# A change to a kernel

A Trainium2 kernel in raw Bass. Each change is traced through the code before it is run; then its result is given, and at the end why.

## The inputs

From the reference program:

~~~python
kernel_name = 'mk_lm_tower_d1_tok_ids1024_r4_6ead93'
~~~

The reference program's inputs, by name, type and shape:

~~~text
x: int32 [4, 1024]
L0_tok_emb_table: float32 [2000, 256]
L0_tok_Wq: float32 [4, 256, 64]
L0_tok_bq: float32 [4, 64]
L0_tok_Wk: float32 [4, 256, 64]
L0_tok_bk: float32 [4, 64]
L0_tok_Wv: float32 [4, 256, 64]
L0_tok_bv: float32 [4, 64]
L0_tok_Wf: float32 [256, 256]
L0_tok_bf: float32 [256]
L0_attn_Wq: float32 [256, 1024]
L0_attn_Wkv: float32 [256, 2048]
L0_attn_Wout: float32 [1024, 256]
L0_attn_b_out: float32 [256]
L0_attn_pos_emb: float32 [64, 64]
L0_ffn_router_w: float32 [8, 256]
L0_ffn_w1: float32 [8, 256, 1024]
L0_ffn_w2: float32 [8, 1024, 256]
~~~

## The kernel

This version passes the check below. Parts that the changes do not touch are left out, as marked.

~~~python
from contextlib import ExitStack
import concourse.bass as bass
from concourse import mybir
F32 = mybir.dt.float32
I32 = mybir.dt.int32
U32 = mybir.dt.uint32
ALU = mybir.AluOpType
ACT = mybir.ActivationFunctionType
AX = mybir.AxisListType.X
ds = bass.ds
P = 128
B, S, D = 4, 1024, 256
R = B * S
T = S // P
NT = R // P
KC = D // P
HB = 512
H1, DH = 4, 64
H2 = 16
NPAIR = B * H2 // 2
EPS = 1e-5
TMAX = DH
E, FF, TOPK = 8, 1024, 2
NR = R * TOPK
FC = FF // P
class Count:
    def __init__(self, eng, sem, base=0):
        self.eng, self.sem, self.base, self.n = eng, sem, base, 0
    def inc(self, instruction):
        self.n += 1
        instruction.then_inc(self.sem, 1)
    def link(self, instruction):
        self.inc(instruction)
        self.eng.wait_ge(self.sem, self.base + self.n)
# ... lines 35 to 38 left out
        last = nc.vector.bn_stats(stats[:, i, :], x[:, i, :])
# ... lines 40 to 42 left out
        last = nc.vector.bn_aggr(mv[:, i, :], stats[:, i, :])
# ... lines 44 to 46 left out
        last = nc.vector.tensor_scalar(out[:, i, :], x[:, i, :], mv[:, i, 0:1], rstd[:, i:i + 1],
                                       ALU.subtract, ALU.mult)
    inc_last(last)
def token_stage(nc, keep, ids, emb, pos, wq, bq, wk, bk, wv, bv, wf, bf, b_out):
    with ExitStack() as ctx:
        def sb(name, shape, dt=F32):
            return ctx.enter_context(nc.sbuf_tensor(name, shape, dt))
        def sem(name):
            return ctx.enter_context(nc.semaphore(name))
        rows, hT = keep.rows, keep.hT
# ... lines 57 to 66 left out
        v = sb("v1", [P, T, D])
# ... lines 68 to 82 left out
        s_zz, s_var, s_root, s_c = sem("zn_ready"), sem("var_ready"), sem("root_ready"), sem("dve_chain1")
# ... lines 84 to 98 left out
        block = ctx.enter_context(nc.Block())
# ... lines 100 to 116 left out
        def _(pool):
            pool.wait_ge(s_ids, 16)
            for b in range(B):
                for t in range(b * T, (b + 1) * T):
                    pool.indirect_dma_start(rows[:, t, :], None, emb,
                                            bass.IndirectOffsetOnAxis(ap=ids_sb[:, t:t + 1], axis=0)).then_inc(s_gather, 16)
                pool.wait_ge(s_gather, 16 * (b + 1) * T)
                pool.sem_inc(s_batch, 1)
# ... lines 125 to 232 left out
        def _(pe):
            pe.wait_ge(s_w, n_w)
            with pe.Fori(0, B) as b:
# ... lines 236 to 311 left out
                for j, (name, g, h, who) in enumerate(jobs):
                    if name == "zT":
                        transposes(j, z, g, h)
                    elif name == "ff":
                        if g == 0:
                            pe.wait_ge(s_xT, b * n_act + 2 * KC + 8 + 2 * KC)
# ... lines 318 to 329 left out
PER, RISE = 5, 2
BLOCKS = (TMAX // RISE)
TAIL = BLOCKS * PER
BODY = S - TAIL
def hinge_blocks():
    out = []
    l = 1
    while True:
        a0 = next((a for a in range(BLOCKS) if 0.61 * PER * (a + 1) + 0.3 > RISE * a + l), BLOCKS)
        a1 = (TMAX - 1 - l) // RISE
        if a0 > a1:
            return out
        out.append((l, a0, a1 + 1))
# ... lines 343 to 349 stand in the diff
RING = 4
NBANK = 6
SLOTS = 4
# ... lines 353 to 361 left out
def cope_stage(nc, keep, a, saved):
    with ExitStack() as ctx:
        def sb(name, shape, dt=F32):
            return ctx.enter_context(nc.sbuf_tensor(name, shape, dt))
        def sem(name):
            return ctx.enter_context(nc.semaphore(name))
        rows, hT, ident = keep.rows, keep.hT, keep.ident
        w_in = sb("w_in", [P, 3, KC, P])
        wout = [sb(f"wout{s}", [P, D]) for s in range(SLOTS)]
        pos = sb("pos2", [P, TMAX])
        zero, lack = sb("zero", [P, 1]), sb("lack", [P, 1])
        found = sb("found", [P, 3])
# ... lines 374 to 384 stand in the diff
        relu = [sb(f"relu{i}", [P, T * PER * max(a1 - a0 for l, a0, a1 in HINGES[i::N_RELU])]) for i in range(N_RELU)]
        pieces = sb("pieces", [P, T, TAIL])
# ... lines 387 to 390 left out
        ent = [sb(f"ent{i}", [P, T, TMAX]) for i in range(2)]
        slope, bend = sb("slope", [P, T, TMAX]), sb("bend", [P, T, TMAX])
# ... lines 393 to 397 left out
        pv = ctx.enter_context(nc.psum_tensor("pv", [P, S], F32))
        s_const, s_w = sem("consts_in"), sem("pair_weights_in")
        s_wo, s_prep = sem("output_weights_in"), sem("entries_prepared")
        s_set, s_ones = sem("memsets_done"), sem("ones_set")
        s_fa, s_fd = sem("bank_full_for_act"), sem("bank_full_for_dve")
        s_ra, s_rd = sem("bank_read_by_act"), sem("bank_read_by_dve")
        s_zero = sem("shift_row_zeroed")
# ... lines 405 to 411 stand in the diff
            return [("tail", s, i, "act") for i in range(3)] + [("ent", s, 0, "act")]
        def pair_jobs(s):
# ... lines 414 to 418 left out
        def slot_plan(s):
            nxt, nnxt = (s + 1) % SLOTS, (s + 2) % SLOTS
            plan = [[("row", s, h, "act") for h in range(2)] + [("tt", s, i, "act") for i in range(2)]
                    + [("body", nxt, i, "dve") for i in body_jobs(0)]]
            for m in range(1, GROUPS):
# ... lines 424 to 437 stand in the diff
        pro_plan = [[j for js in pair_jobs(0) for j in js] + tail_jobs(0)]
        pro_plan += [[("body", 0, i, "dve") for i in body_jobs(m)] for m in range(GROUPS)]
# ... lines 440 to 443 left out
        pro = [j for g in pro_plan for j in g]
        turn = [j for p in body_plan for g in p for j in g if is_job(j)]
        pad = -len(turn) % NBANK
        index = {}
        counts = {"act": 0, "dve": 0}
        last_of_bank = {}
        info = {}
# ... lines 451 to 462 left out
        n_turn = place("turn", turn, 0)
        assert [j[3] for j in pro[-NBANK:]] == [j[3] for j in turn[-NBANK:]]
        class Place:
            def __init__(self, eng, part, it):
                self.eng, self.part, self.it = eng, part, it
            def at(self, who, n, part=None):
                part = part or self.part
                if part == "pro":
                    return n
                return n_pro[who] + self.it * n_turn[who] + n
# ... lines 473 to 479 stand in the diff
            b, _, before = w.job(j)
            if before is None and w.part == "pro":
                return bank[b]
            part, prev = before
            who, n = prev[3], info[before][1]
            if part == w.part:
                w.eng.wait_ge(s_ra if who == "act" else s_rd, w.at(who, n))
            else:
                total = (n_pro if part == "pro" else n_turn)[who]
                w.eng.wait_ge(s_ra if who == "act" else s_rd, w.at(who, n - total))
            return bank[b]
        def pe_need(w, part, j):
            who, n = j[3], info[(part, j)][1]
            w.eng.wait_ge(s_ra if who == "act" else s_rd, w.at(who, n, part))
        def pe_job(w, j, b_of):
            kind, s, i, who = j
            ps = pe_take(w, j)
# ... lines 497 to 521 left out
            elif kind == "tt":
                part, half = divmod(i, 2)
                c0, c1 = (0, P) if part == 0 else (P, TAIL)
                for n in range(4):
                    last = nc.tensor.transpose(ps[0:c1 - c0, n * P:(n + 1) * P], f[s % 2][:, 4 * half + n, c0:c1], ident[:, :])
            elif kind == "sT":
                m, h = divmod(i, 2)
# ... lines 529 to 539 stand in the diff
        def pair_place(it, s):
            if s < 2:
                n = it * 2 + 1
# ... lines 543 to 546 left out
        def _(pe):
            pe.wait_ge(s_const, 16 * 3)
            pe.wait_ge(s_set, N_SET2)
# ... lines 550 to 557 left out
            with pe.Fori(0, NPAIR // 2) as it:
                w = Place(pe, "turn", it)
                for s in range(SLOTS):
# ... lines 561 to 573 stand in the diff
                                w.head(s_m, s, 1, 1)
                            if j[0] == "tt" and j[2] == 0:
                                w.head(s_xt, s, 1, 1)
                            if j[0] == "sT" and j[2] == 2:
                                pe_need(w, "turn", ("row", s, 1, "act"))
                            if j[0] == "pq" and j[2] == 0:
                                pe.wait_ge(s_w, it * (2 * 48) + 48 * (2 + s // 2))
                            if j[0] == "tail" and j[2] == 0:
                                if s % 2 == 0:
# ... lines 583 to 590 stand in the diff
        def act_read(w, j):
            b, n, _ = w.job(j)
            w.eng.wait_ge(s_fa, w.at("act", n))
            return bank[b]
        def act_job(w, j):
            kind, s, i, _ = j
            ps = act_read(w, j)
            half = slice(i % 2 * HB, (i % 2 + 1) * HB)
            if kind in ("pq", "pk"):
                dst, scale = (q, 1.0) if kind == "pq" else (k, DH ** -0.5)
                for e in range(2):
                    last = nc.scalar.activation(dst[s + e][0:DH, half], ps[e * DH:(e + 1) * DH, :], ACT.Copy, scale=scale)
            elif kind == "pv":
# ... lines 604 to 610 stand in the diff
                src = ps[:, 0:(t1 - t0) * TAIL].rearrange("p (t c) -> p t c", t=t1 - t0)
                nc.scalar.activation(gate[:, t0:t1, :], src, ACT.Tanh, scale=0.5)
                last = nc.scalar.activation(f[s % 2][:, t0:t1, :], src, ACT.Copy)
# ... lines 614 to 621 left out
                    last = nc.scalar.activation(ex[1][0:TAIL - P, half], ps[0:TAIL - P, :], ACT.Copy)
            elif kind == "sT":
                m = i // 2
# ... lines 625 to 631 stand in the diff
        N_DVE = len(OWN)
        def buffer_free(w, s, n):
            p, before = n - N_RELU, 0
# ... lines 635 to 645 left out
        def act_hinges(w, s, m):
            for n in groups_of_hinges(m):
                l, a0, a1 = HINGES[n]
                if n == 0:
                    w.head(s_p, s, 1, 1)
                buffer_free(w, s, n)
                cols = (a1 - a0) * PER
                nc.scalar.activation(relu[n % N_RELU][:, 0:T * cols].rearrange("p (t c) -> p t c", t=T),
                                     above[:, :, a0 * PER:a1 * PER], ACT.Relu, bias=keep.minus[:, l:l + 1]).then_inc(s_relu, 1)
        def act_check(w, s):
# ... lines 656 to 658 left out
            w.head(s_seen, s, 3, 1)
            nc.scalar.activation(gate[:, :, :], over[:, :, :], ACT.Relu, accum_out=breach[:, s % 2, 1:2]).then_inc(s_seen, 1)
# ... lines 661 to 666 stand in the diff
                last = nc.scalar.activation(f[s % 2][:, t, :], f[s % 2][:, t, :], ACT.Exp, bias=nmax[s % 2][:, t:t + 1])
            last.then_inc(s_xt, 1)
        @block.scalar
        def _(act):
            act.wait_ge(s_set, N_SET2)
# ... lines 672 to 684 left out
            with act.Fori(0, NPAIR // 2) as it:
                w = Place(act, "turn", it)
                for s in range(SLOTS):
                    for gi, g in enumerate(body_plan[s]):
# ... lines 689 to 711 stand in the diff
        def low_of(tab, a0, a1, l):
            first = RISE * a0 + l
            return tab[:, :, first:RISE * (a1 - 1) + l + 1:RISE].rearrange("p t (a o) -> p t a o", o=1)\
                .to_broadcast([P, T, a1 - a0, PER])
        def blocks(ap, a0, a1):
            return ap[:, :, a0 * PER:a1 * PER].rearrange("p t (a r) -> p t a r", r=PER)
# ... lines 718 to 725 stand in the diff
                                                  carry[:, :, :].rearrange("p t c -> p (t c)"),
                                                  gate[:, :, :].rearrange("p t c -> p (t c)"), 0.0, ALU.mult, ALU.add))
                nc.vector.scalar_tensor_tensor(above[:, :, :], above[:, :, :], 0.5,
                                               table[:, 0:1, :].to_broadcast([P, T, TAIL]), ALU.mult, ALU.add).then_inc(s_p, 1)
            else:
                w.head(s_p, s, 1, 1)
                w.head(s_prep, s, 3, 3)
                link(nc.vector.tensor_tensor(blocks(gate, 0, BLOCKS), blocks(above, 0, BLOCKS), low_of(slope, 0, BLOCKS, 0), ALU.mult))
# ... lines 734 to 746 stand in the diff
                cols = (a1 - a0) * PER
                w.head(s_relu, s, len(HINGES), n + 1)
                line = relu[n % N_RELU][:, 0:T * cols]
                by_block = line.rearrange("p (t a r) -> p t a r", t=T, r=PER)
                if n not in OWN:
                    nc.vector.tensor_tensor(by_block if n else blocks(pieces, a0, a1), by_block,
                                            low_of(bend, a0, a1, l), ALU.mult).then_inc(s_part, 1)
                else:
                    link(nc.vector.tensor_tensor(by_block, by_block, low_of(bend, a0, a1, l), ALU.mult))
                    nc.vector.tensor_tensor(f[s % 2][:, :, a0 * PER:a1 * PER], f[s % 2][:, :, a0 * PER:a1 * PER],
                                            line.rearrange("p (t c) -> p t c", t=T), ALU.add).then_inc(s_dadd, 1)
                    w.head(s_dadd, s, N_DVE, OWN.index(n) + 1)
        def dve_full(w, j):
            b, n, _ = w.job(j)
            w.eng.wait_ge(s_fd, w.at("dve", n))
            return bank[b]
        def dve_job(w, j, rows_at=None):
            kind, s, i, _ = j
            ps = dve_full(w, j)
# ... lines 766 to 775 left out
            last.then_inc(s_rd, 1)
        def dve_last(w, s, link):
# ... lines 778 to 783 left out
            w.eng.wait_ge(s_rd, w.at("dve", w.job(("body", s % SLOTS, 2 * T - 1, "dve"))[1]))
# ... lines 785 to 788 left out
            nc.vector.tensor_tensor(shift[e][:, :], ent[e][:, :, TMAX - 1], bm[:, :], ALU.subtract).then_inc(s_m, 1)
        N_LAST = 6
        per_head = N_FIRST + N_DVE + N_LAST
        @block.vector
        def _(dve):
# ... lines 794 to 811 stand in the diff
            w = Place(dve, "pro", 0)
            chain = Count(dve, s_c)
            for gi, g in enumerate(pro_plan):
                if gi:
# ... lines 816 to 837 stand in the diff
                            dve_last(w, s + 1, chain.link)
                    if s == 0:
                        dve.wait_ge(s_saved, 16)
# ... lines 841 to 846 stand in the diff
            nc.vector.tensor_reduce(keep.excess[:, :], found[:, :], AX, ALU.max).then_inc(s_rev, 1)
            dve.wait_ge(s_rev, 1)
        @block.gpsimd
# ... lines 850 to 856 stand in the diff
                                        ALU.subtract).then_inc(s_prep, 1)
                w.head(s_prep, s, 3, 1)
# ... lines 859 to 861 left out
                nc.gpsimd.tensor_tensor(blocks(f[e], 0, BLOCKS), blocks(f[e], 0, BLOCKS), low_of(ent[e], 0, BLOCKS, 0),
                                        ALU.add).then_inc(s_prep, 1)
            def pool_hinges(w, s):
                w.head(s_p, s, 1, 1)
                if w.part == "turn":
# ... lines 867 to 886 stand in the diff
                w = Place(pool, "turn", it)
                for s in range(SLOTS):
# ... lines 889 to 894 stand in the diff
        def weights_used(s):
            if s == 2:
# ... lines 897 to 899 left out
        def _(sp):
            sp.dma_start(saved.rearrange("(t p) d -> p t d", p=P), rows[:, :, :]).then_inc(s_saved, 16)
            sp.dma_start(pos[0:DH, :], a["L0_attn_pos_emb"]).then_inc(s_const, 16)
            sp.dma_start(table[:, :, :].rearrange("p a c -> p (a c)"), a["tables"].rearrange("a c -> (a c)").partition_broadcast(P)).then_inc(s_const, 16)
# ... lines 904 to 906 left out
            def pair_weights(col):
                for x, src, c in ((0, wq_r, col), (1, wkv_r, col), (2, wkv_r, col + H2 * DH)):
# ... lines 909 to 915 stand in the diff
                w = Place(sp, "turn", it)
                for s in (0, 2):
                    _, hp = pair_place(it, s)
                    col, odd = sp.snap(hp * P), sp.snap(hp * P + DH)
                    sp.wait_ge(s_ra, w.at("act", weights_used(s)))
                    pair_weights(col)
# ... lines 922 to 930 stand in the diff
        low = ctx.enter_context(nc.sbuf_tensor("lowest", [1, 2], F32))
        s_line, s_low, s_is, s_flag = (ctx.enter_context(nc.semaphore(x)) for x in
                                       ("breach_in_line", "lowest_found", "breach_judged", "flag_set"))
        block = ctx.enter_context(nc.Block())
        @block.tensor
        def _(pe):
            nc.tensor.matmul(line[:, :], keep.excess[:, :], keep.ident[:, :], start=True, stop=True).then_inc(s_line, 1)
        @block.vector
        def _(dve):
            dve.wait_ge(s_line, 1)
            nc.vector.tensor_reduce(low[:, 0:1], line[:, :], AX, ALU.max).then_inc(s_low, 1)
            dve.wait_ge(s_low, 1)
            nc.vector.tensor_scalar(low[:, 1:2], low[:, 0:1], 0.0, None, ALU.is_gt).then_inc(s_is, 1)
            dve.wait_ge(s_is, 1)
            nc.vector.tensor_copy(keep.flag[:, :], low[:, 1:2]).then_inc(s_flag, 1)
            dve.wait_ge(s_flag, 1)
def general_cope_stage(nc, keep, a, saved):
    with ExitStack() as ctx:
        def sb(name, shape, dt=F32):
            return ctx.enter_context(nc.sbuf_tensor(name, shape, dt))
        def sem(name):
            return ctx.enter_context(nc.semaphore(name))
        rows, hT, ident = keep.rows, keep.hT, keep.ident
        w_in, wout = sb("gw_in", [P, 3, KC, P]), sb("gwout", [P, D])
# ... lines 955 to 957 left out
        qt, ent, slope = sb("gqt", [DH, P]), sb("gent", [P, TMAX]), sb("gslope", [P, TMAX])
        gate, p, f, part, ones = (sb(n, [P, S]) for n in ("ggate", "gp", "gf", "gpart", "gones"))
# ... lines 960 to 963 left out
        s_const, s_w, s_set = sem("g_consts_in"), sem("g_weights_in"), sem("g_set")
        s_pj, s_pjc, s_vt, s_vc = sem("g_projected"), sem("g_qkv_copied"), sem("g_v_turned"), sem("g_v_copied")
        s_qt, s_sc, s_cp, s_f, s_c = sem("g_q_tile"), sem("g_scores"), sem("g_scores_copied"), sem("g_max"), sem("g_dve_chain")
# ... lines 967 to 969 left out
        block = ctx.enter_context(nc.Block())
        PB = H2 // 2
        CHAIN = 5 + 3 * (TMAX - 1) + 3
        @block.sync
        def _(sp):
# ... lines 975 to 993 left out
        def _(pe):
# ... lines 995 to 1037 left out
        def _(act):
# ... lines 1039 to 1120 left out
def route_stage(nc, keep, a, xp):
    with ExitStack() as ctx:
        def sb(name, shape, dt=F32):
            return ctx.enter_context(nc.sbuf_tensor(name, shape, dt))
        def sem(name):
            return ctx.enter_context(nc.semaphore(name))
        rows = keep.rows
# ... lines 1128 to 1138 left out
        both = sb("both", [P, NT, E])
        before, total = sb("before", [P, NT, E]), sb("total", [P, NT, E])
# ... lines 1141 to 1149 left out
        s_in, s_set, s_var, s_root, s_c = sem("router_in"), sem("set3"), sem("var3"), sem("root3"), sem("dve_chain3")
# ... lines 1151 to 1153 left out
        block = ctx.enter_context(nc.Block())
        @block.sync
        def _(sp):
            with nc.allow_non_contiguous_dma(reason="the router's weights, transposed: 8 KB"):
                for c in range(KC):
                    sp.dma_start(rw[:, c, :], a["L0_ffn_router_w"][:, c * P:(c + 1) * P].rearrange("e p -> p e")).then_inc(s_in, 16)
# ... lines 1160 to 1229 left out
        def _(act):
            with act.Fori(0, B) as b:
                act.wait_ge(s_var, b + 1)
                nc.scalar.activation(rstd[:, :], mv[:, :, 1], ACT.Sqrt, bias=keep.eps[:, :]).then_inc(s_root, 1)
                for i in range(4):
                    c, h = divmod(i, 2)
                    act.wait_ge(s_tr, b * 4 + i + 1)
                    nc.scalar.activation(nT[:, c, h * HB:(h + 1) * HB], work[i][:, :], ACT.Copy).then_inc(s_nT, 1)
                act.wait_ge(s_e, b + 1)
                nc.scalar.activation(ratio[:, :], diff[:, :], ACT.Exp).then_inc(s_ed, 1)
# ... lines 1240 to 1263 left out
def expert_stage(nc, keep, a, xp, yp):
    with ExitStack() as ctx:
        def sb(name, shape, dt=F32):
            return ctx.enter_context(nc.sbuf_tensor(name, shape, dt))
        def sem(name):
            return ctx.enter_context(nc.semaphore(name))
        CR = NR // E
# ... lines 1271 to 1275 left out
        hT = sb("hT4", [P, FC, CR])
# ... lines 1277 to 1279 left out
        py = [ctx.enter_context(nc.psum_tensor(f"py{i}", [P, HB], F32)) for i in range(3)]
# ... lines 1281 to 1284 left out
        block = ctx.enter_context(nc.Block())
# ... lines 1286 to 1288 left out
        def _(sp):
            def load(e, i):
                at = slice(e, e + 1) if isinstance(e, int) else ds(e, 1)
                sp.dma_start(x[i][:, :, :], xv[at].rearrange("o p t d -> p (o t) d")).then_inc(s_in[i], 16)
                sp.dma_start(w1[i][:, :, :], a["L0_ffn_w1"][at].rearrange("o (c p) f -> p (o c) f", p=P)).then_inc(s_in[i], 16)
                sp.dma_start(w2[i][:, :, :], a["L0_ffn_w2"][at].rearrange("o (c p) f -> p (o c) f", p=P)).then_inc(s_in[i], 16)
            load(0, 0)
            load(1, 1)
            with sp.Fori(0, E // 2 - 1) as it:
                for i in range(2):
                    e = sp.snap(it * 2 + i + 2)
                    sp.wait_ge(s_ys, it * (2 * NY) + (i + 1) * NY)
                    load(e, i)
        @block.gpsimd
        def _(pool):
            with pool.Fori(0, E // 2) as it:
                for i in range(2):
                    e = pool.snap(it * 2 + i)
                    pool.wait_ge(s_ys, it * (2 * NY) + (i + 1) * NY)
                    pool.dma_start(yv[ds(e, 1)].rearrange("o p t d -> p (o t) d"), y[i][:, :, :]).then_inc(s_out, 16)
            pool.wait_ge(s_out, 16 * E)
        @block.tensor
        def _(pe):
# ... lines 1312 to 1339 left out
        def _(act):
            with act.Fori(0, E // 2) as it:
                for i in range(2):
                    nh, ny = it * (2 * NH) + i * NH, it * (2 * NY) + i * NY
                    act.wait_ge(s_y, ny)
                    for j in range(NH):
                        f, h = divmod(j, CR // HB)
                        act.wait_ge(s_h, nh + j + 1)
                        nc.scalar.activation(hT[:, f, h * HB:(h + 1) * HB], ph[j % 3][:, :], ACT.Gelu).then_inc(s_g, 1)
        @block.vector
        def _(dve):
            with dve.Fori(0, E // 2) as it:
                for i in range(2):
                    nx, ny = it * 8 + i * 4, it * (2 * NY) + i * NY
                    for j in range(4):
                        c, h = divmod(j, 2)
                        dve.wait_ge(s_tr, nx + j + 1)
                        nc.vector.tensor_copy(xT[:, c, h * HB:(h + 1) * HB], pt[j % 2][:, :]).then_inc(s_xT, 1)
                    dve.wait_ge(s_out, it * 32 + max(i - 1, 0) * 16)
                    for j in range(NY):
                        dve.wait_ge(s_y, ny + j + 1)
                        nc.vector.tensor_copy(y[i][:, 2 * j:2 * j + 2, :], py[j % 3][:, :].rearrange("p (k d) -> p k d", k=2)).then_inc(s_ys, 1)
def combine_stage(nc, keep, yp, out):
    with ExitStack() as ctx:
        RG = 6
        got = [ctx.enter_context(nc.sbuf_tensor(f"got{i}", [P, TOPK, D], F32)) for i in range(RG)]
        s_got = [ctx.enter_context(nc.semaphore(f"gathered{i}")) for i in range(RG)]
        s_sum, s_first, s_out = (ctx.enter_context(nc.semaphore(x)) for x in ("summed", "first_added", "out_written"))
        block = ctx.enter_context(nc.Block())
        @block.gpsimd
        def _(pool):
            for t in range(NT):
                if t >= RG:
                    pool.wait_ge(s_sum, t - RG + 1)
                for i in range(TOPK):
                    pool.indirect_dma_start(got[t % RG][:, i, :], None, yp,
                                            bass.IndirectOffsetOnAxis(ap=keep.place[:, i, t:t + 1], axis=0)).then_inc(s_got[t % RG], 16)
        @block.vector
        def _(dve):
            for t in range(NT):
                dve.wait_ge(s_got[t % RG], 32 * (t // RG + 1))
                row = keep.rows[:, t, :]
                nc.vector.scalar_tensor_tensor(row, got[t % RG][:, 0, :], keep.weight[:, 0, t:t + 1], row, ALU.mult, ALU.add).then_inc(s_first, 1)
                dve.wait_ge(s_first, t + 1)
                nc.vector.scalar_tensor_tensor(row, got[t % RG][:, 1, :], keep.weight[:, 1, t:t + 1], row, ALU.mult, ALU.add).then_inc(s_sum, 1)
        @block.sync
        def _(sp):
            for t in range(0, NT, 4):
                sp.wait_ge(s_sum, t + 4)
                sp.dma_start(out[t * P:(t + 4) * P, :].rearrange("(t p) d -> p t d", p=P), keep.rows[:, t:t + 4, :]).then_inc(s_out, 16)
            sp.wait_ge(s_out, 16 * (NT // 4))
class Keep:
    pass
def program(nc, a, out):
    with ExitStack() as ctx:
        def sb(name, shape, dt=F32):
            return ctx.enter_context(nc.sbuf_tensor(name, shape, dt))
        keep = Keep()
        keep.ident = sb("ident", [P, P])
        keep.eps = sb("eps", [P, 1])
        keep.excess = sb("excess", [P, 1])
        keep.minus = sb("minus", [P, 32])
        keep.flag = sb("flag", [1, 1], I32)
        keep.rows = sb("rows", [P, NT, D])
        with nc.sbuf_tensor("hT", [P, KC, R], F32) as keep.hT:
            constants(nc, keep)
            token_stage(nc, keep, a["ids"], a["L0_tok_emb_table"], a["pos"], a["L0_tok_Wq"], a["L0_tok_bq"],
                        a["L0_tok_Wk"], a["L0_tok_bk"], a["L0_tok_Wv"], a["L0_tok_bv"], a["L0_tok_Wf"],
                        a["L0_tok_bf"], a["L0_attn_b_out"])
            saved = nc.dram_tensor("saved_rows", [R, D], F32, kind="Internal").ap()
            cope_stage(nc, keep, a, saved)
            verdict_stage(nc, keep)
            general_cope_stage(nc, keep, a, saved)
        keep.place = sb("place", [P, TOPK, NT], I32)
        keep.weight = sb("weight", [P, TOPK, NT])
        xp = nc.dram_tensor("sorted_rows", [NR, D], F32, kind="Internal").ap()
        yp = nc.dram_tensor("sorted_results", [NR, D], F32, kind="Internal").ap()
        route_stage(nc, keep, a, xp)
        expert_stage(nc, keep, a, xp, yp)
        combine_stage(nc, keep, yp, out)
def constants(nc, keep):
    with nc.semaphore("zeros_set") as s_zero, nc.semaphore("const_set") as s_set, nc.Block() as block:
        @block.gpsimd
        def _(pool):
            nc.gpsimd.memset(keep.ident[:, :], 0.0).then_inc(s_zero, 1)
            nc.gpsimd.memset(keep.eps[:, :], EPS).then_inc(s_zero, 1)
            pool.wait_ge(s_zero, 2)
            nc.gpsimd.affine_select(out=keep.ident[:, :], in_=keep.ident[:, :], compare_op=ALU.not_equal, fill=1.0,
                                    base=0, pattern=[[-1, P]], channel_multiplier=1).then_inc(s_set, 1)
            pool.wait_ge(s_set, 1)
def kernel(**inputs):
    import numpy as _np
    import concourse.bacc as _bacc
    from concourse.bass_utils import run_bass_kernel_spmd as _run
    nc = _bacc.Bacc("TRN2", target_bir_lowering=False, num_devices=1)
    arrays = {k: _np.ascontiguousarray(v) for k, v in inputs.items() if k != "x"}
# ... lines 1436 to 1438 left out
    angle = _np.arange(S, dtype=_np.float32)[:, None] * div.astype(_np.float32)
    pos = _np.zeros((S, D), _np.float32)
    pos[:, 0::2], pos[:, 1::2] = _np.sin(angle), _np.cos(angle)
    arrays["pos"] = _np.ascontiguousarray(pos[::-1])
    arrays["tables"] = cope_tables()
    arrays["number"] = _np.arange(TMAX, dtype=_np.float32)
    arrays["minus"] = -_np.arange(32, dtype=_np.float32)
    feed, aps = {}, {}
    for name, v in arrays.items():
        feed[f"in_{name}"] = v
        aps[name] = nc.dram_tensor(f"in_{name}", v.shape, I32 if v.dtype.kind == "i" else F32, kind="ExternalInput").ap()
    out = nc.dram_tensor("out_rows", [R, D], F32, kind="ExternalOutput").ap()
    program(nc, aps, out)
    r = _run(nc, [feed], core_ids=[0])
    return _np.ascontiguousarray(r.results[0]["out_rows"][::-1].reshape(B, S, D))
~~~

## The check

Each version is built for the chip and then run in the instruction-level simulator with its race detector on. The run must end, and the outputs must be finite and agree with the reference within bounds. A version can fail by a data race, a semaphore race, a deadlock, NaN or inf, wrong values, a read of memory that it has not written, or a refusal by the build. The simulator fills memory that was never written with NaN and refuses most reads of bytes that still belong to an earlier tile. The race detector takes semaphore waits and drains, with what follows from them, as order. Queue order serves between TensorE's matmuls and transposes, except in the row-tile case below; on another engine it does not order a compute instruction's write after an earlier compute instruction's read, whatever the distance. It also counts as data races, when nothing orders them, two engines on one PSUM bank and 32-partition quadrant, reads included; two matmuls from different row tiles of one tiling mode into one bank and quadrant; and two Pool instructions in which different Q7 cores both read or both write the same 16 partitions, the cores being counted from each operand's start partition. A wait on an engine's compute instruction covers its earlier compute instructions. Most reads of SBUF or PSUM bytes last written under another tensor's name are refused, padding included.

## Change 1, to the kernel above

~~~diff
--- before.py
+++ after.py
@@ -343,7 +343,7 @@
         l += 1
 HINGES = hinge_blocks()
 N_RELU = 4
-POOL = [n for n in range(1, 18) if n % 3]
+POOL = [1, 2, 3, 5, 6, 8, 9, 11, 13]
 N_POOL = len(POOL)
 CHECK_AT = 2
 GROUPS = T
@@ -374,11 +374,12 @@
         q = [sb(f"q{s}", [P, S]) for s in range(SLOTS)]
         k = [sb(f"k{s}", [P, S]) for s in range(SLOTS)]
         vT = sb("vT", [P, S])
-        v1 = [sb(f"v1_{s}", [P, T, P]) for s in range(SLOTS)]
+        v = [sb(f"values{s}", [P, T, DH]) for s in range(SLOTS)]
         ex = [sb(f"ex{i}", [P, S]) for i in range(RING)]
-        nsum = sb("nsum", [P, S])
+        prod = sb("prod", [P, S])
+        esum = sb("esum", [P, S])
         rcol = sb("rcol", [P, T])
-        pick = sb("pick", [P, 1])
+        one = sb("one", [P, 1])
         gate = sb("gate", [P, T, TAIL])
         above = sb("above_low", [P, T, TAIL])
         f = [sb(f"f{i}", [P, T, TAIL]) for i in range(2)]
@@ -405,7 +406,8 @@
         s_p, s_over, s_seen, s_relu = sem("p_ready"), sem("over_ready"), sem("p_checked"), sem("relu_ready")
         s_part, s_padd, s_dadd = sem("hinge_for_pool"), sem("hinge_added_by_pool"), sem("hinge_added_by_dve")
         s_gate = sem("gate_used")
-        s_m, s_xt, s_pvm, s_copied = sem("max_known"), sem("tail_exp_ready"), sem("product_done"), sem("products_copied")
+        s_m, s_xt, s_pvm, s_copied = sem("max_known"), sem("tail_exp_ready"), sem("products_done"), sem("products_copied")
+        s_es = sem("exps_summed")
         s_saved = sem("rows_saved")
         s_c, s_rev = sem("dve_chain2"), sem("breach_known")
         def tail_jobs(s):
@@ -424,14 +426,14 @@
                 g = [("sT", s, 2 * m + h, "act") for h in range(2)]
                 if m == 1:
                     g += [("tt", s, i, "act") for i in (2, 3)]
-                else:
-                    g += [("PV", s, m - 2)]
                 g += [("body", nxt, i, "dve") for i in body_jobs(m)]
+                if m in (3, 5, 7):
+                    g += [("PV", s, m // 2 - 1)]
                 if m in (1, 3):
                     g += pair_jobs(nnxt)[m // 2] if s % 2 == 0 else pair_jobs(nxt)[2 + m // 2]
                 if m == GROUPS - 1:
                     tails = tail_jobs(nnxt)
-                    g += tails[:3] + [("PV", s, m - 1), ("PV", s, m)] + tails[3:]
+                    g += tails[:2] + [("PV", s, T // 2 - 1)] + tails[2:]
                     g += [("sum", s, 0, "dve")] + [("out", s, i, "dve") for i in range(4)]
                 plan.append(g)
             return plan
@@ -473,7 +475,7 @@
             def job(self, j):
                 return info[(self.part, j)]
             def head(self, sem, s, per, n):
-                n += s * per + (T if sem is s_pvm else 1 if sem in (s_copied, s_zero) else 0)
+                n += s * per + (per if sem in (s_pvm, s_es, s_copied, s_zero) else 0)
                 assert n > 0
                 self.eng.wait_ge(sem, n if self.part == "pro" else self.it * (SLOTS * per) + n)
         def pe_take(w, j):
@@ -529,11 +531,11 @@
                 last = nc.tensor.matmul(ps[:, :], k[s][:, m * P:(m + 1) * P], q[s][:, h * HB:(h + 1) * HB], start=True, stop=True)
             elif kind == "sum":
                 for t in range(T):
-                    last = nc.tensor.matmul(ps[:, t:t + 1], nsum[:, t * P:(t + 1) * P], pick[:, :], start=True, stop=True)
+                    last = nc.tensor.matmul(ps[:, t:t + 1], esum[:, t * P:(t + 1) * P], one[:, :], start=True, stop=True)
             elif kind == "out":
                 for n in range(2):
                     t = 2 * i + n
-                    last = nc.tensor.matmul(ps[:, n * D:(n + 1) * D], nsum[:, t * P:(t + 1) * P], wout[s][:, :], start=True, stop=True)
+                    last = nc.tensor.matmul(ps[:, n * D:(n + 1) * D], prod[:, t * P:(t + 1) * P], wout[s][:, :], start=True, stop=True)
             last.then_inc(s_fa if who == "act" else s_fd, 1)
             return last
         block = ctx.enter_context(nc.Block())
@@ -561,13 +563,15 @@
                     for gi, g in enumerate(body_plan[s]):
                         for j in g:
                             if j[0] == "PV":
-                                m = j[2]
-                                pe_need(w, "turn", ("sT", s, 2 * m + 1, "act") if m > 1 else ("tt", s, 2 * m + 1, "act"))
-                                if m == 0:
+                                p = j[2]
+                                pe_need(w, "turn", ("sT", s, 4 * p + 3, "act") if p else ("tt", s, 3, "act"))
+                                if p == 0:
                                     w.head(s_copied, s, 1, 0)
                                 for h in range(2):
-                                    last = nc.tensor.matmul(pv[:, h * HB:(h + 1) * HB], v1[s][:, m, :], ex[m % RING][:, h * HB:(h + 1) * HB],
-                                                            start=(m == 0), stop=(m == T - 1))
+                                    for e in range(2):
+                                        last = nc.tensor.matmul(pv[e * DH:(e + 1) * DH, h * HB:(h + 1) * HB], v[s][:, 2 * p + e, :],
+                                                                ex[(2 * p + e) % RING][:, h * HB:(h + 1) * HB],
+                                                                start=(p == 0), stop=(p == T // 2 - 1))
                                 last.then_inc(s_pvm, 1)
                                 continue
                             if j[0] == "row" and j[2] == 0:
@@ -583,8 +587,9 @@
                                     pe_need(w, "turn", ("pk", (s + 2) % SLOTS, 1, "act"))
                                 w.head(s_zero, s, 1, 0)
                             if j[0] == "out" and j[2] == 0:
-                                pe.wait_ge(s_wo, it * (2 * 32) + 32 * (1 + s // 2))
+                                pe.wait_ge(s_wo, it * (2 * 64) + 64 * (1 + s // 2))
                             if j[0] == "sum":
+                                w.head(s_es, s, T - 1, T - 1)
                                 w.head(s_copied, s, 1, 1)
                             b_of = pe.snap(pair_place(it, s)[0]) if j[0] in ("pq", "pk", "pv") else 0
                             pe_job(w, j, b_of)
@@ -604,7 +609,7 @@
                 last = nc.scalar.activation(vT[:, half], ps[:, :], ACT.Copy)
             elif kind == "vtr":
                 for e in range(2):
-                    last = nc.scalar.activation(v1[s + e][:, 4 * i:4 * i + 4, 0:DH],
+                    last = nc.scalar.activation(v[s + e][:, 4 * i:4 * i + 4, :],
                                                 ps[:, :].rearrange("p (n d) -> p n d", n=4)[:, :, e * DH:(e + 1) * DH], ACT.Copy)
             elif kind == "tail":
                 t0, t1 = 3 * i, min(3 * i + 3, T)
@@ -625,7 +630,7 @@
                 last = nc.scalar.activation(ex[m % RING][:, half], ps[:, :], ACT.Exp)
             last.then_inc(s_ra, 1)
         def groups_of_hinges(m):
-            cuts = [0, 0, 2, 5, 8, 12, 17, len(HINGES), len(HINGES)]
+            cuts = [0, 3, 5, 8, 11, 15, 19, len(HINGES), len(HINGES)]
             return range(cuts[m], cuts[m + 1])
         N_PART = N_POOL + 1
         OWN = [n for n in range(1, len(HINGES)) if n not in POOL]
@@ -661,6 +666,14 @@
             w.head(s_seen, s, 3, 2)
             nc.scalar.activation(gate[:, :, 0], above[:, :, TAIL - 1], ACT.Relu, scale=-1.0, bias=lack[:, :],
                                  accum_out=breach[:, s % 2, 2:3]).then_inc(s_seen, 1)
+        def copy_products(w, s):
+            w.head(s_pvm, s, T // 2, T // 2)
+            n = info[("turn", ("out", (s - 1) % SLOTS, 3, "dve"))][1]
+            w.eng.wait_ge(s_rd, w.at("dve", n if s else n - n_turn["dve"]))
+            nc.scalar.activation(prod[:, :], pv[:, :], ACT.Copy).then_inc(s_copied, 1)
+        def ring_free(w, s, m):
+            w.head(s_pvm, s, T // 2, (m - RING) // 2 + 1)
+            w.head(s_es, s, T - 1, max(m - RING, 1) if m >= RING else m + 1 - RING)
         def tail_exp(w, s):
             w.head(s_m, s, 1, 1)
             for t in range(T):
@@ -689,23 +702,19 @@
                         for j in g:
                             if j[0] == "PV" or j[3] != "act":
                                 continue
-                            if j[0] == "tt" and j[2] in (0, 2):
-                                w.head(s_pvm, s, T, j[2] // 2 + 1 - RING)
-                            if j[0] == "sT" and j[2] % 2 == 0:
-                                m = j[2] // 2
-                                w.head(s_pvm, s, T, m + 1 - RING)
+                            if j[2] % 2 == 0 and (j[0] == "sT" or j[0] == "tt"):
+                                ring_free(w, s, j[2] // 2)
+                            if j[0] == "tail" and j[2] == 0:
+                                act_hinges(w, s + 1, GROUPS - 2)
+                                copy_products(w, s)
                             if j[0] == "tail" and j[2] == 0:
                                 w.head(s_gate, s, 1, 2)
                                 w.head(s_seen, s, 3, 6)
                             if j[0] == "tt" and j[2] == 2:
                                 w.eng.wait_ge(s_ra, w.at("act", w.job(("sT", s, 3, "act"))[1]))
                             act_job(w, j)
-                            if j[0] == "tail" and j[2] == 2:
-                                w.head(s_pvm, s, T, T)
-                                n = info[("turn", ("out", (s - 1) % SLOTS, 3, "dve"))][1]
-                                act.wait_ge(s_rd, w.at("dve", n if s else n - n_turn["dve"]))
-                                nc.scalar.activation(nsum[:, :], pv[:, :], ACT.Copy).then_inc(s_copied, 1)
-                        act_hinges(w, s + 1, gi)
+                        if gi != GROUPS - 2:
+                            act_hinges(w, s + 1, gi)
                         if gi == CHECK_AT:
                             act_check(w, s + 1)
                     tail_exp(w, s + 1)
@@ -718,8 +727,8 @@
         def dve_first(w, s, part, link):
             e = s % 2
             if part == 0:
-                w.eng.wait_ge(s_ra, after_ent(w, s))
-                if w.part == "turn":
+                w.eng.wait_ge(s_ra, after_copy(w, s, ("tail", s % SLOTS, 2, "act")))
+                if s:
                     w.head(s_seen, s, 3, 0)
                     w.head(s_over, s, 1, 0)
                 link(nc.vector.tensor_tensor_scan(above[:, :, :].rearrange("p t c -> p (t c)"),
@@ -734,13 +743,10 @@
                 nc.vector.tensor_tensor(f[e][:, :, :], f[e][:, :, :], gate[:, :, :], ALU.add).then_inc(s_gate, 1)
                 w.head(s_gate, s, 1, 1)
         N_FIRST = 2
-        def after_ent(w, s):
+        def after_copy(w, s, j):
             if w.part == "pro":
-                return w.at("act", info[("pro", ("ent", 0, 0, "act"))][1])
-            if s == 1:
-                n = info[("turn", ("ent", 1, 0, "act"))][1]
-                return w.at("act", n - n_turn["act"])
-            return w.at("act", info[("turn", ("ent", s % SLOTS, 0, "act"))][1])
+                return w.at("act", info[("pro", j)][1])
+            return w.at("act", info[("turn", j)][1] - (n_turn["act"] if s == 1 else 0))
         def dve_hinges(w, s, m, link):
             for n in groups_of_hinges(m):
                 l, a0, a1 = HINGES[n]
@@ -794,18 +800,14 @@
             for s in range(SLOTS):
                 nc.vector.memset(q[s][DH:P, :], 0.0).then_inc(s_set, 1)
                 nc.vector.memset(k[s][DH:P, :], 0.0).then_inc(s_ones, 1)
-                nc.vector.memset(v1[s][:, :, DH:P], 1.0).then_inc(s_set, 1)
-                nc.vector.memset(wout[s][DH:P, :], 0.0).then_inc(s_set, 1)
-            for ap, val in ((zero[:, :], 0.0), (slope[:, :, TMAX - 1:TMAX], 0.0),
+            for ap, val in ((one[:, :], 1.0), (zero[:, :], 0.0), (slope[:, :, TMAX - 1:TMAX], 0.0),
                             (found[:, :], 0.0), (pos[DH:P, :], 0.0),
                             (lack[:, :], float(TMAX - 1 - RISE * (BLOCKS - 1)))):
                 nc.vector.memset(ap, val).then_inc(s_set, 1)
             nc.vector.memset(carry[:, :, :], 1.0).then_inc(s_ones, 1)
-            nc.vector.memset(pick[:, :], 0.0).then_inc(s_ones, 1)
-            dve.wait_ge(s_ones, SLOTS + 2)
+            dve.wait_ge(s_ones, SLOTS + 1)
             for s in range(SLOTS):
                 nc.vector.memset(k[s][DH:DH + 1, :], 1.0).then_inc(s_set, 1)
-            nc.vector.memset(pick[DH:DH + 1, :], 1.0).then_inc(s_set, 1)
             nc.vector.memset(carry[:, :, 0:1], 0.0).then_inc(s_set, 1)
             dve.wait_ge(s_const, 16 * 3)
             dve.wait_ge(s_set, N_SET2)
@@ -816,22 +818,22 @@
                     for j in g:
                         if j[3] == "dve":
                             dve_job(w, j)
-                    if gi <= 2:
-                        dve_first(w, 0, gi - 1, chain.link)
+                    if gi == 1:
+                        dve_first(w, 0, 0, chain.link)
+                        dve_first(w, 0, 1, chain.link)
                     dve_hinges(w, 0, gi - 1, chain.link)
             dve_last(w, 0, chain.link)
-            assert chain.n == per_head, (chain.n, per_head)
+            dve_first(w, 1, 0, chain.link)
+            assert chain.n == per_head + 1
             with dve.Fori(0, NPAIR // 2) as it:
                 w = Place(dve, "turn", it)
                 for s in range(SLOTS):
-                    chain = Count(dve, s_c, it * (SLOTS * per_head) + (s + 1) * per_head)
+                    chain = Count(dve, s_c, it * (SLOTS * per_head) + (s + 1) * per_head + 1)
                     for gi, g in enumerate(body_plan[s]):
-                        if gi == 0:
-                            dve_first(w, s + 1, 0, chain.link)
                         for j in g:
                             if j[0] == "body":
                                 dve_job(w, j)
-                        if gi == 1:
+                        if gi == 0:
                             dve_first(w, s + 1, 1, chain.link)
                         dve_hinges(w, s + 1, gi, chain.link)
                         if gi == GROUPS - 2:
@@ -841,6 +843,7 @@
                     for j in body_plan[s][-1]:
                         if j[0] == "sum":
                             dve_job(w, j)
+                            dve_first(w, s + 2, 0, chain.link)
                             w.eng.wait_ge(s_rd, w.at("dve", w.job(j)[1]))
                         elif j[0] == "out":
                             dve_job(w, j, [dve.snap(((it * 2 + s // 2) // (H2 // 2)) * T + 2 * j[2] + n) for n in range(2)])
@@ -850,7 +853,7 @@
         def _(pool):
             def prepare(w, s):
                 e = s % 2
-                w.eng.wait_ge(s_ra, after_ent(w, s))
+                w.eng.wait_ge(s_ra, after_copy(w, s, ("ent", s % SLOTS, 0, "act")))
                 if w.part == "turn":
                     w.head(s_dadd, s, N_DVE, 0)
                 nc.gpsimd.tensor_tensor(slope[:, :, 0:TMAX - 1], ent[e][:, :, 1:TMAX], ent[e][:, :, 0:TMAX - 1],
@@ -867,20 +870,36 @@
                     w.head(s_seen, s, 3, 0)
                 nc.gpsimd.tensor_tensor(over[:, :, :], above[:, :, :], table[:, 1:2, :].to_broadcast([P, T, TAIL]),
                                         ALU.subtract).then_inc(s_over, 1)
-                for i, n in enumerate(POOL):
-                    l, a0, a1 = HINGES[n]
-                    w.head(s_part, s, N_PART, i + 2)
-                    if i:
-                        w.head(s_padd, s, N_POOL, i)
-                    cols = slice(a0 * PER, a1 * PER)
-                    nc.gpsimd.tensor_tensor(pieces[:, :, cols], pieces[:, :, cols],
-                                            relu[n % N_RELU][:, 0:T * (a1 - a0) * PER].rearrange("p (t c) -> p t c", t=T),
-                                            ALU.add).then_inc(s_padd, 1)
+                for m in range(GROUPS):
+                    for n in groups_of_hinges(m):
+                        if n not in POOL:
+                            continue
+                        l, a0, a1 = HINGES[n]
+                        i = POOL.index(n)
+                        w.head(s_part, s, N_PART, i + 2)
+                        if i:
+                            w.head(s_padd, s, N_POOL, i)
+                        cols = slice(a0 * PER, a1 * PER)
+                        nc.gpsimd.tensor_tensor(pieces[:, :, cols], pieces[:, :, cols],
+                                                relu[n % N_RELU][:, 0:T * (a1 - a0) * PER].rearrange("p (t c) -> p t c", t=T),
+                                                ALU.add).then_inc(s_padd, 1)
+                    if m and w.part == "turn":
+                        add_exp(w, s - 1, m)
+            def add_exp(w, s, m):
+                w.eng.wait_ge(s_ra, w.at("act", info[("turn", ("tt", s, 3, "act") if m == 1 else ("sT", s, 2 * m + 1, "act"))][1]))
+                if m == 1:
+                    n = info[("turn", ("sum", (s - 1) % SLOTS, 0, "dve"))][1]
+                    w.eng.wait_ge(s_rd, w.at("dve", n if s else n - n_turn["dve"]))
+                    nc.gpsimd.tensor_tensor(esum[:, :], ex[0][:, :], ex[1][:, :], ALU.add).then_inc(s_es, 1)
+                else:
+                    w.head(s_es, s, T - 1, m - 1)
+                    nc.gpsimd.tensor_tensor(esum[:, :], esum[:, :], ex[m % RING][:, :], ALU.add).then_inc(s_es, 1)
             pool.wait_ge(s_set, N_SET2)
             pool.wait_ge(s_const, 16 * 3)
             pool.sem_inc(s_zero, 1)
             pool.sem_inc(s_copied, 1)
-            pool.sem_inc(s_pvm, T)
+            pool.sem_inc(s_pvm, T // 2)
+            pool.sem_inc(s_es, T - 1)
             prepare(Place(pool, "pro", 0), 0)
             pool_hinges(Place(pool, "pro", 0), 0)
             with pool.Fori(0, NPAIR // 2) as it:
@@ -889,6 +908,7 @@
                     prepare(w, s + 1)
                     pool_hinges(w, s + 1)
                     pool.wait_ge(s_ra, w.at("act", info[("turn", ("sT", s, 2 * T - 1, "act"))][1]))
+                    w.head(s_es, s, T - 1, T - 1)
                     z = zero[DH:DH + 1, 0:1].to_broadcast([1, S])
                     nc.gpsimd.tensor_tensor(q[s][DH:DH + 1, :], z, z, ALU.add).then_inc(s_zero, 1)
                     w.head(s_zero, s, 1, 1)
@@ -909,7 +929,8 @@
                     sp.dma_start(w_in[:, x, :, :], src[:, :, ds(c, P)]).then_inc(s_w, 16)
             def out_weights(even, odd, s):
                 for e, at in enumerate((even, odd)):
-                    sp.dma_start(wout[s + e][0:DH, :], a["L0_attn_Wout"][ds(at, DH), :]).then_inc(s_wo, 16)
+                    for half in (slice(0, DH), slice(DH, P)):
+                        sp.dma_start(wout[s + e][half, :], a["L0_attn_Wout"][ds(at, DH), :]).then_inc(s_wo, 16)
             pair_weights(0)
             out_weights(0, DH, 0)
             with sp.Fori(0, NPAIR // 2) as it:
@@ -922,9 +943,9 @@
                     sp.wait_ge(s_ra, w.at("act", info[("turn", ("row", s, 1, "act"))][1]))
                     out_weights(col, odd, (s + 2) % SLOTS)
             sp.wait_ge(s_saved, 16)
-            sp.wait_ge(s_wo, 32 * (NPAIR + 1))
+            sp.wait_ge(s_wo, 64 * (NPAIR + 1))
             sp.wait_ge(s_w, 48 * (NPAIR + 1))
-N_SET2 = 4 * SLOTS + 5 + 2
+N_SET2 = 2 * SLOTS + 6 + 1
 def verdict_stage(nc, keep):
     with ExitStack() as ctx:
         line = ctx.enter_context(nc.psum_tensor("line", [1, P], F32))
~~~

### Trace

1. Hunks in order.
- `POOL` becomes 9 hinges.
- `v1` becomes `v` (DH columns), `nsum` becomes `prod` and `esum`, `pick` becomes `one`.
- `s_es` is new.
- PV jobs become four pairs, placed in groups 3, 5, 7 and 7.
- `head` adds `per` for `s_pvm`, `s_es`, `s_copied`, `s_zero`.
- "sum" and "out" read `esum` and `prod`.
- PV writes two partition halves of `pv`; the `s_wo` counts double.
- vtr fills `v`, the hinge cuts move, and `copy_products` and `ring_free` are new.
- Group 6's ACT hinges and the copy move before tail 0.
- `dve_first` part 0 moves a head earlier, and `after_copy` replaces `after_ent`.
- Memsets and `N_SET2` change; Pool gains `add_exp`; `wout` is loaded in both halves.

2. Hinge numbers. With BLOCKS 32, `a0` is the first a with 1.05a > l-3.35, and `a1=(63-l)//2`. At l=23 these are 19 and 20; at l=24 they are 20 and 19, so len(HINGES)=23. The cuts give 0-2, 3-4, 5-7, 8-10, 11-14, 15-18, 19-22 and an empty group. OWN is 4, 7, 10, 12, 14..22, so 13. `s_part` runs over n=0 and the nine POOL entries: N_PART=10, and POOL[i] is increment i+2. The counts agree. `buffer_free` is partly left out.

3. Space. `v1` was 4×4096 bytes, `v` is 4×2048; `esum` adds 4096. Net use falls by 4096 bytes.

4. Memset counts. `s_set` gets 4 (q) + 6 (list) + 4 (k row) + 1 (carry) = 15, and `N_SET2 = 8+6+1` is 15. `s_ones` gets 4+1, matching `SLOTS + 1`. `one` is written whole. `wout` rows DH:P, no longer memset, come from the second DMA. Each `out_weights` posts 4×16=64, as in `it * (2 * 64) + 64 * (1 + s // 2)`.

5. PV legality. Outputs sit at partitions 0 and 64, with 64 stationary columns and K=128. These are two column tiles on one row tile, so the row-tile conflict does not arise. Does the second `start=True` wipe the first half's partial sum? The Trainium skill's PSUM page says that clearing covers the bank times the quadrants written; e=0 owns quadrants 0-1 and e=1 owns 2-3. Each half accumulates p=0..3 separately. The arithmetic holds: `prod` rows 0:64 carry even key tiles, rows 64:128 odd ones, and `wout` repeats the same rows, so K=128 adds both. `esum` times `one` sums all keys.

6. Ring reuse. Per head `s_pvm` rises 4 and `s_es` 7, each with an initial credit of one head. For m=4 `ring_free` asks pvm 1 and es max(0,1)=1: PV0 and the first add read ex[0] and ex[1]. m=5 asks 1 and 1. m=6 asks 2 and 2, where add 2 reads ex[2]. m=7 asks 2 and 3. For m=0 of the next head the offsets are (-4)//2+1=-1 and -3: third pair (tiles 4, 5) and fourth add (tile 4). m=1 gives -1 and -2, m=2 gives 0 and -1, m=3 gives 0 and 0. Every slot is covered. The smallest absolute values for s=0 are 3 and 4, so the assertion holds.

7. Producers of `ex`. PV0 waits tt 3, which follows sT 3 and tt 1 on ACT; PV p waits sT 4p+3 (7, 11, 15). `add_exp` waits tt 3 or sT 2m+1. Within Pool, m=2 waits es 1, up to m=7 waiting es 6. Overwriting `esum` at m=1 waits for DVE's read of the previous head's sum; at it=0, s=0 that becomes a value near `n_pro`, already reached. The PE sum waits es 7 of its own head.

8. Pool core overlap. The q-row add starts at partition 64, so other cores serve those partitions than in the full-height adds. `w.head(s_es, s, T - 1, T - 1)` before it and the `s_zero` wait after it separate both sides. The final pieces add (n=13, group 4) is earlier than the last exp add and is covered too.

9. Does ACT waiting before tail 0 deadlock? PE's group 7 order is sT 14, 15, PV2, tail 0, tail 1, PV3, tail 2, ent, sum, out. ACT reads sT 15, runs hinges 19-22, then waits for PV3. PE needs no ACT read of tails 0 and 1 before PV3: with six banks, their earlier users are group 6 jobs or earlier, already read. PV3 needs only sT 15. DVE has read its bodies before waiting for hinges 19-22, which ACT issues before the copy. The copy's wait is the previous head's out 3, which DVE read before entering this head. The cycle does not form.

10. Pool against the hinges. ACT n=9 needs POOL 5, after add 1 (tt 3, group 1). n=13 needs 9, after add 2 (sT 5). n=15 and n=17 need 11 and 13, after add 3 (sT 7). ACT passed all of those jobs earlier. sT 8 needs add 1, behind hinges 1-3 only. Progress continues.

11. Early scan. `dve_first(w, s + 2, 0)` overwrites `above` while head s+1's hinges might still read it. DVE already waited for all 23 relus of s+1, and the `s_seen` (s+2)*3 and `s_over` s+2 waits cover the checks and Pool's read. `gate` is freshly written: the wait is on tail 2 of slot (s+2)%4, placed in this head. At s=3 that is slot 1 in the same turn, so no subtraction, and the code subtracts only for s==1. The gate tanh waits gate s+2 and seen 3s+6. DVE waiting there needs ACT's tail 2, which beyond those waits depends on PV3 and PE's order. The prologue call needs ("tail",1,2) in the "pro" plan; that line is left out, though slot 1's first tails can come from nowhere else.

12. Chain numbers. The prologue makes per_head+1. Turn s starts at base (s+1)*per_head+1 and links 1+13+6+1=21=per_head, so bases meet. `s_p` increments stay one per head in order. Part 1 in group 0 waits `s_prep` 3 before the bend table is used.

13. `pv` and `prod` reuse. PV0 waits `s_copied` of the previous head; the copy waits four pair increments, so PE and ACT do not meet in those banks. `prod` is overwritten only after out 3 of the previous head was read by DVE, hence after PE finished.

14. Weighing. No printed line yields a fault. The riskiest new access is the early scan writing `above`, closed by the relu, `s_seen` and `s_over` waits; next is Pool's read of `ex`, closed by `ring_free`. Residual doubt lies in the omitted prologue plan and `buffer_free`. The forecast is a pass.

Verdict before the run: it passes the check (chance of passing: 82 in 100).

### Result

The version passed the check.

## Why change 1 passed

A near version failed with a data race:

~~~text
RaceCondition: Serialization hazard (Pool instruction with Q7 core 4 reading SBUF partitions 64-79 then Pool instruction with Q7 core 0 reading SBUF partitions 64-79): the earlier instruction is Pool instruction #74 and engine Pool is only synchronized with Pool instructions through #73 when the current instruction issues; two Q7 cores both reading, or both writing, the same 16 SBUF partitions at the same time can corrupt data and hang the Pool engine (seen on trn2 hardware). Make the Pool engine wait for the earlier instruction's completion before it issues the current one.
Earlier instruction:
[cut]
~~~

From that version to this one (the hunks that bear on the fault; 17 others are left out):

~~~diff
--- before.py
+++ after.py
@@ -907,4 +909,5 @@
                     pool_hinges(w, s + 1)
                     pool.wait_ge(s_ra, w.at("act", info[("turn", ("sT", s, 2 * T - 1, "act"))][1]))
+                    w.head(s_es, s, T - 1, T - 1)
                     z = zero[DH:DH + 1, 0:1].to_broadcast([1, S])
                     nc.gpsimd.tensor_tensor(q[s][DH:DH + 1, :], z, z, ALU.add).then_inc(s_zero, 1)
~~~

The easiest place to break is the end of each Pool turn. `add_exp` with m=7 runs an add over `esum[:, :]` and `ex[m % RING][:, :]` from partition 0. The next Pool compute instruction reads `zero[DH:DH + 1, 0:1]` and writes `q[s][DH:DH + 1, :]`, both starting at partition 64. Cores count from each operand's start, so partitions 64-79 belong to core 4 in the first instruction and core 0 in the second. The wait between them in both versions, for `("sT", s, 2 * T - 1, "act")`, is met by ACT, and the m=7 add waits for that same read. It says nothing about the add's completion.

This version adds `w.head(s_es, s, T - 1, T - 1)`, which needs the head's seventh increment, the one on that add. It also covers the earlier `pieces` adds.

The near version lacked only this wait here, and its message names core 4, then core 0, on partitions 64-79, with Pool synchronized through #73 and not #74. Most likely #74 is the m=7 add. The rule comes from the message.

In the kernel before the change no exp add stood there. The last `pieces` add was likely covered through ACT's `buffer_free`, whose body is partly left out.

On a chip. No chip run of this version is shown, and a pass in the simulator leaves that open.

The trace in hindsight. The forecast was right. Step 8 decided it: it saw that the row add starts at partition 64, so other cores serve those partitions, and it closed this with the `s_es` wait. Recounted: 23 hinges, 13 in OWN, 15 memset increments, 21 links per head, and the ring waits for m=0 to 7.

Step 14 ranked the early scan as riskiest, while the near version broke at the add of step 8. Step 11 took slot 1's prologue tails as given from a left-out plan, and step 10 rested on the partly left-out `buffer_free`. The pass settles both for the simulator only.

To carry over. When a Pool instruction over all partitions is newly placed before one whose operands start at a later partition, check for a wait on the newcomer's own completion; a wait on its input's producer does not cover it.
